# A change to a kernel

A Trainium2 kernel in raw Bass. Each change is traced through the code before it is run; then its result is given, and at the end why.

## The inputs

From the reference program:

~~~python
kernel_name = 'mk_perceiver_d2_seqx_r8_9b854c'
~~~

The reference program's inputs, by name, type and shape:

~~~text
x: float32 [128, 32, 128]
ctx_1024: float32 [128, 257, 128]
mask_1x1xSxS2_fk0: float32 [1, 1, 32, 257]
mask_BxS2_bk0: bool [128, 257]
L0_attn_w_qkv: float32 [128, 3072]
L0_attn_w_out: float32 [1024, 128]
L0_attn_b_out: float32 [128]
L0_ffn_ln1_weight: float32 [128]
L0_ffn_ln1_bias: float32 [128]
L0_ffn_ln2_weight: float32 [128]
L0_ffn_ln2_bias: float32 [128]
L0_ffn_qkv_weight: float32 [192, 128]
L0_ffn_proj_weight: float32 [128, 128]
L0_ffn_router_weight: float32 [128, 8]
L0_ffn_moe_w1: float32 [8, 128, 256]
L0_ffn_moe_w2: float32 [8, 256, 128]
L1_xattn_Wq: float32 [128, 128]
L1_xattn_Wk: float32 [128, 128]
L1_xattn_Wv: float32 [128, 128]
L1_xattn_Wo: float32 [128, 128]
L1_attn_norm_w: float32 [128]
L1_attn_Wq: float32 [128, 1024]
L1_attn_Wkv: float32 [128, 1024]
L1_attn_Wout: float32 [512, 128]
L1_attn_q_gamma: float32 [16, 64]
L1_attn_k_gamma: float32 [8, 64]
L1_ffn_w1s: float32 [128, 512]
L1_ffn_w2s: float32 [128, 512]
L1_ffn_w3s: float32 [512, 128]
L1_ffn_W1: float32 [8, 128, 512]
L1_ffn_W2: float32 [8, 128, 512]
L1_ffn_W3: float32 [8, 512, 128]
L1_ffn_Wg: float32 [128, 8]
~~~

## The kernel

This version passes the check below. Parts that the changes do not touch are left out, as marked.

~~~python
from contextlib import ExitStack
import numpy as np
import concourse.bass as bass
from concourse import mybir
ALU = mybir.AluOpType
ACT = mybir.ActivationFunctionType
F32 = mybir.dt.float32
U8 = mybir.dt.uint8
U32 = mybir.dt.uint32
AX = mybir.AxisListType.X
P = 128
B, S, D = 128, 32, 128
# ... lines 13 to 15 left out
JC = 86
NJ = 3
JR = 96
JP = NJ * JC
# ... lines 20 to 31 left out
def wait(eng, sem, value):
    if isinstance(value, int) and value <= 0:
        return
    eng.wait_ge(sem, value)
def wait_apart(eng, sem, value):
    wait(eng, sem, value)
    if not isinstance(value, int):
        eng.wait_ge(sem, 1)
# ... lines 40 to 50 left out
def warm_up(pe, k, bank, n):
    for _ in range(n):
        pe.matmul(bank[:, :], k.ident[:, :], k.X[:, 0:4, :], start=True, stop=True)
# ... lines 54 to 115 left out
        def sb(name, shape, dt=F32):
            return ctx.enter_context(nc.sbuf_tensor("glu_" + name, shape, dt))
        sems = []
        def sem(name):
            sems.append(ctx.enter_context(nc.semaphore("glu_" + name)))
            return sems[-1]
# ... lines 122 to 170 left out
            def transpose(t, slot):
                pe.wait_ge(normed, t + 1)
                wait(pe, xt_ready, t)
                pe.transpose(pX[:, 0:P], xn[slot % 2][:, :], k.ident[:, :]).then_inc(turned, 1)
# ... lines 175 to 272 left out
            def add(t, slot):
                dve.wait_ge(y_ready, t + 1)
                residual_tile(dve, k, t, pY[:, 0:D], added, 2 * t)
# ... lines 276 to 294 left out
def spread(ap, n):
    return ap.unsqueeze(2).broadcast_to([ap.shape[0], ap.shape[1], n])
def stage_linear_attention(nc, k, wqkv, wout, bout):
    H, DH = 16, 64
    HALF = 8
    W = HALF * DH
    NC = W // P
    SCALE = DH ** -0.5
    with ExitStack() as ctx:
        def sb(name, shape, dt=F32):
            return ctx.enter_context(nc.sbuf_tensor("lin_" + name, shape, dt))
        sems = []
        def sem(name):
            sems.append(ctx.enter_context(nc.semaphore("lin_" + name)))
            return sems[-1]
# ... lines 310 to 316 left out
        qT = [sb(f"q_T{i}", [P, NC, P]) for i in range(2)]
# ... lines 318 to 327 left out
        pQ, pK, pV, pQT = k.bank[0:4]
        pB = k.bank[4:8]
        OC, MC = slice(0, P), slice(P, 2 * P)
        pA, pX, pY = pB[0:2], pB[2], pB[3]
        weights = sem("weights_loaded")
# ... lines 333 to 335 left out
        q_made, k_made, v_made = sem("q_made"), sem("k_made"), sem("v_made")
# ... lines 337 to 340 left out
        v_copied = sem("v_copied")
# ... lines 342 to 356 left out
        def _(pe):
# ... lines 358 to 398 left out
            def o(t, h):
                u = unit(t, h)
                pe.wait_ge(v_copied, u + 1)
# ... lines 402 to 447 left out
        def _(act):
            def x_copy(t, slot):
                act.wait_ge(turned, t + 1)
                wait(act, v_made, 2 * (t - 2) + 2)
                act.activation(xT[slot][:, :], pX[:, MC], ACT.Copy).then_inc(xt_ready, 1)
            def o_copy(t, slot, h):
                act.wait_ge(o_made, unit(t, h) + 1)
                wait(act, y_made, t - 1)
                for b in range(BT):
                    act.activation(oT[slot][:, h, :, S * b:S * b + S], pB[b][:, OC].rearrange("p (c n) -> p c n", n=S),
                                   ACT.Copy).then_inc(o_copied, 1)
            def a_copy(t, h):
                u = unit(t, h)
                wait(act, o_made, u - 1)
                for half in range(2):
                    act.wait_ge(a_made, 2 * u + 1 + half)
                    act.activation(am[h][:, half::2, :], pA[half][:, MC].rearrange("p (g n) -> p g n", n=S),
                                   ACT.Copy).then_inc(a_copied, 1)
            def qt_copy(t, h):
# ... lines 467 to 469 left out
                act.activation(qT[h][:, :, :], pQT[:, :].rearrange("p (c n) -> p c n", n=P), ACT.Copy).then_inc(qt_copied, 1)
            def body(t, slot, first, last):
                if first:
                    x_copy(t, slot)
                for h in range(2):
# ... lines 475 to 482 left out
                    act.wait_ge(v_made, u + 1)
                    wait(act, o_made, u - 1)
                    act.activation(vs[h][:, :], pV[:, :], ACT.Copy, scale=SCALE).then_inc(v_copied, 1)
# ... lines 486 to 499 left out
        def _(pool):
            def k_norm(u, h):
                pool.wait_ge(krec, u + 1)
                k3 = ks[h][:, :, :].rearrange("p c (b n) -> p (c b) n", n=S)
                pool.tensor_tensor(k3, k3, spread(rk[h][:, :], S), ALU.mult).then_inc(knorm, 1)
# ... lines 505 to 521 left out
        def _(dve):
            def norm(t, slot):
                wait(dve, turned, t - 1)
                dve.tensor_scalar(xn[slot][:, :], k.X[:, t, :], k.MV[:, t, 0:1], k.RSTD[:, ts(t, 1)],
                                  ALU.subtract, ALU.mult).then_inc(normed, 1)
            def add(t):
                dve.wait_ge(y_made, t + 1)
                dve.wait_ge(biased, t + 1)
                residual_tile(dve, k, t, pY[:, MC], added, 2 * t)
            def k_sum(u, h):
                dve.wait_ge(kexp, u + 1)
                dve.tensor_reduce(kz[h][:, :], ks[h][:, :, :].rearrange("p c (b n) -> p (c b) n", n=S),
                                  AX, ALU.add).then_inc(ksum, 1)
# ... lines 535 to 537 left out
            def body(t, slot, first, last):
# ... lines 539 to 541 left out
                for h in range(2):
# ... lines 543 to 545 left out
                    dve.tensor_reduce(qm[h][:, :], q3, AX, ALU.max).then_inc(qmax, 1)
# ... lines 547 to 552 left out
                    dve.tensor_tensor(qs[h][:, :, :], q3, spread(qm[h][:, :], DH), ALU.subtract).then_inc(qshift, 1)
                    if h or not first:
                        k_sum(u - 1, 1 - h)
                    dve.wait_ge(k_made, u + 1)
                    k3 = pK[:, :].rearrange("p (c n) -> p c n", n=S)
                    dve.tensor_reduce(km[h][:, :], k3, AX, ALU.max).then_inc(kmax, 1)
# ... lines 559 to 562 left out
                    dve.tensor_tensor(ks[h][:, :, :].rearrange("p c (b n) -> p (c b) n", n=S), k3,
                                      spread(km[h][:, :], S), ALU.subtract).then_inc(kshift, 1)
                    dve.wait_ge(qexp, u + 1)
                    dve.tensor_reduce(qz[h][:, :], qs[h][:, :, :], AX, ALU.add).then_inc(qsum, 1)
# ... lines 567 to 574 left out
def stage_clamped_attention(nc, k, wq, wkv, wout, gamma, normw, causal):
    H, DH = 8, 64
    KH = 4
    NQ, NK = H * DH // P, KH * DH // P
    CLAMP = 50.0
    SCALE = DH ** -0.5
    V1 = DH + 1
    with ExitStack() as ctx:
        def sb(name, shape, dt=F32):
            return ctx.enter_context(nc.sbuf_tensor("gqa_" + name, shape, dt))
        sems = []
        def sem(name):
            sems.append(ctx.enter_context(nc.semaphore("gqa_" + name)))
            return sems[-1]
# ... lines 589 to 603 left out
        qk = [sb(f"qk_unit{i}", [P, (H + KH) * DH]) for i in range(2)]
        qT = [sb(f"q_T{i}", [P, NQ, P]) for i in range(2)]
        kT = [sb(f"k_T{i}", [P, NK, P]) for i in range(2)]
        va = [sb(f"v_ones{i}", [P, KH, V1]) for i in range(2)]
# ... lines 608 to 614 left out
        pQ, pKV, pT0, pT1 = k.bank[0:4]
        pS, pO = k.bank[4:6], k.bank[6:8]
# ... lines 617 to 619 left out
        weights = sem("weights_loaded")
# ... lines 621 to 624 left out
        copied, squared, v_copied = sem("qk_copied"), sem("squared"), sem("v_copied")
        ssum, smin, rnorm, scaled = sem("norm2_done"), sem("norm2_min_done"), sem("rnorm_done"), sem("qk_scaled")
        t_made, qt_copied, kt_copied = sem("qk_transposed"), sem("qT_copied"), sem("kT_copied")
        s_made, tanhed, exped, masked = sem("scores_made"), sem("tanh_done"), sem("exp_done"), sem("p_masked")
        pv_made, recip, onorm, osum = sem("pv_made"), sem("recip_done"), sem("o_normed"), sem("o_summed")
        ot_made, ot_copied, y_made = sem("o_transposed"), sem("oT_copied"), sem("y_made")
# ... lines 631 to 634 left out
        def ago(t, h, n):
            return (t - (n - h + 1) // 2, (h - n) % 2)
# ... lines 637 to 643 left out
        def _(pe):
            def x_transpose(t, slot):
                pe.wait_ge(normed, t + 1)
                wait(pe, tanhed, 2 * t - 2)
                pe.transpose(pS[0][:, XC], xn[slot][:, :], k.ident[:, :]).then_inc(turned, 1)
# ... lines 649 to 652 left out
            def kv(t, slot, h):
                wait(pe, v_copied, unit(t, h))
                pe.matmul(pKV[:, :], xT[slot][:, :], w_kv[:, h, :], start=True, stop=True).then_inc(kv_made, 1)
            def qk_transpose(t, h, turns):
                u = unit(t, h)
                pe.wait_ge(scaled, 2 * u + 2)
                wait(pe, qt_copied, u)
                wait(pe, kt_copied, u)
                wait(pe, ot_copied, turns)
# ... lines 662 to 665 left out
                m.then_inc(t_made, 1)
            def scores(t, h):
                u = unit(t, h)
                pe.wait_ge(qt_copied, u + 1)
                pe.wait_ge(kt_copied, u + 1)
                wait(pe, tanhed, u)
                pe.sem_inc(pe_waited, 1)
                for c in range(NK):
                    for part in range(2):
                        r = slice(DH * part, DH * part + DH)
                        for b in range(BT):
                            n = slice(S * b, S * b + S)
                            m = pe.matmul(pS[part][n, 2 * S * c:2 * S * c + 2 * S], kT[h][r, c, n],
                                          qT[h][r, 2 * c:2 * c + 2, n], start=True, stop=True)
                m.then_inc(s_made, 1)
            def pv(t, h):
                u = unit(t, h)
                pe.wait_ge(masked, u + 1)
                wait(pe, onorm, u)
                pe.sem_inc(pe_waited, 1)
                for part in range(2):
                    for i in range(4):
                        for b in range(BT):
                            n = slice(S * b, S * b + S)
                            m = pe.matmul(pO[part][n, i * V1:(i + 1) * V1], pm[h][n, 4 * part + i, :],
                                          va[h][n, 2 * (i // 2) + part, :], start=True, stop=True)
                m.then_inc(pv_made, 1)
            def o_transpose(t, slot, copies):
                pe.wait_ge(osum, 2 * t + 2)
                pe.wait_ge(qt_copied, copies)
                for c in range(2 * NK):
                    m = pe.transpose(pT0[:, c * P:(c + 1) * P], os_[slot][:, c // NK, 2 * (c % NK):2 * (c % NK) + 2, :],
                                     k.ident[:, :])
                m.then_inc(ot_made, 1)
            def y(t, slot, tanhs):
                pe.wait_ge(ot_copied, t + 1)
# ... lines 702 to 706 left out
            def body(t, slot, first, last):
# ... lines 708 to 711 left out
                third = not isinstance(t, int) or t >= 2
# ... lines 713 to 731 left out
                if last:
# ... lines 733 to 738 left out
                    pv(t, 1)
                    o_transpose(t, slot, u)
# ... lines 741 to 744 left out
        def _(act):
            def x_copy(t, slot):
                act.wait_ge(turned, t + 1)
                wait(act, kv_made, 2 * (t - 2) + 2)
                act.activation(xT[slot][:, :], pS[0][:, XC], ACT.Copy, scale=nw[:, 0:1]).then_inc(xt_ready, 1)
            def kt_copy(t, h):
                u = unit(t, h)
                act.wait_ge(t_made, u + 1)
                wait(act, s_made, u - 1)
                act.activation(kT[h][:, :, :], pT1[:, 0:NK * P].rearrange("p (c n) -> p c n", n=P),
                               ACT.Copy).then_inc(kt_copied, 1)
            def probs(t, h):
                u = unit(t, h)
                act.wait_ge(s_made, u + 1)
                act.activation(th[h][:, :, :], scores_both, ACT.Tanh, scale=1.0 / CLAMP).then_inc(tanhed, 1)
                act.wait_ge(tanhed, u + 1)
                wait(act, masked, u - 1)
                act.activation(ex[h][:, :, :], th[h][:, :, :].rearrange("p k (i q) -> p (k i) q", q=S), ACT.Exp,
                               scale=CLAMP * SCALE).then_inc(exped, 1)
            def o_copy(t, slot):
                act.wait_ge(ot_made, t + 1)
                wait(act, y_made, t - 1)
                act.activation(oT[slot][:, :], pT0[:, :], ACT.Copy).then_inc(ot_copied, 1)
            def body(t, slot, first, last):
# ... lines 769 to 771 left out
                third = not isinstance(t, int) or t >= 2
                for h in range(2):
                    u = unit(t, h)
                    act.wait_ge(q_made, u + 1)
                    wait(act, t_made, u - 1)
                    act.activation(qk[h][:, 0:H * DH], pQ[:, :], ACT.Copy).then_inc(copied, 1)
# ... lines 778 to 780 left out
                    act.activation(qk[h][:, H * DH:], pKV[:, 0:KH * DH], ACT.Copy).then_inc(copied, 1)
                    act.activation(sq[h][:, H * DH:], pKV[:, 0:KH * DH], ACT.Square).then_inc(squared, 1)
                    if h == 0 and third:
                        o_copy(t - 2, slot)
# ... lines 785 to 789 left out
                    act.activation(va[h][:, :, 0:DH], pKV[:, KH * DH:].rearrange("p (g d) -> p g d", d=DH),
                                   ACT.Copy).then_inc(v_copied, 1)
                    if h or not first:
                        kt_copy(*ago(t, h, 1))
                        probs(*ago(t, h, 1))
                if last:
                    o_copy(t - 1, 1 - slot)
                    kt_copy(t, 1)
                    probs(t, 1)
                    o_copy(t, slot)
            steps(act, NT, body)
        @block.gpsimd
        def _(pool):
            def o_sum(t, slot, h):
                u = unit(t, h)
                pool.wait_ge(onorm, u + 1)
                if h == 0:
                    wait(pool, ot_made, t - 1)
# ... lines 808 to 810 left out
            def p_mask(t, h):
# ... lines 812 to 814 left out
                pool.tensor_tensor(pm[h][:, :, :], ex[h][:, :, :], mask[:, :].unsqueeze(1).broadcast_to([P, H, S]),
                                   ALU.mult).then_inc(masked, 1)
            def body(t, slot, first, last):
                if first:
                    pool.wait_ge(weights, 96)
                    for i in range(2):
                        pool.memset(va[i][:, :, DH:V1], 1.0).then_inc(const_set, 1)
                    pool.memset(half_neg[:, :], -0.5).then_inc(const_set, 1)
                    pool.wait_ge(const_set, 3)
                for h in range(2):
                    u = unit(t, h)
                    if not first and not (h == 0 and isinstance(t, int) and t < 2):
                        o_sum(*((t - 1, 1 - slot, 0) if h else (t - 2, slot, 1)))
                    if not first:
                        p_mask(*ago(t, h, 2))
                    pool.wait_ge(smin, u + 1)
                    wait(pool, scaled, 2 * u - 2)
# ... lines 832 to 840 left out
        def _(dve):
            def norm(t, slot):
                wait(dve, turned, t - 1)
                dve.tensor_scalar(xn[slot][:, :], k.X[:, t, :], k.MV[:, t, 0:1], k.RSTD[:, ts(t, 1)],
                                  ALU.subtract, ALU.mult).then_inc(normed, 1)
            def scale(t, h):
# ... lines 847 to 849 left out
                q3 = qk[h][:, 0:H * DH].rearrange("p (g d) -> p g d", d=DH)
                k3 = qk[h][:, H * DH:].rearrange("p (g d) -> p g d", d=DH)
                dve.tensor_tensor(q3, q3, spread(rn[h][:, 0:H], DH), ALU.mult).then_inc(scaled, 1)
                dve.tensor_tensor(k3, k3, spread(rn[h][:, H:H + KH], DH), ALU.mult).then_inc(scaled, 1)
            def qt_copy(t, h):
                u = unit(t, h)
                dve.wait_ge(t_made, u + 1)
                wait(dve, s_made, u - 1)
                dve.tensor_tensor(qT[h][:, :, :], pT0[:, 0:NQ * P].rearrange("p (c n) -> p c n", n=P),
                                  spread(gqk[:, h, :], P), ALU.mult).then_inc(qt_copied, 1)
            def o_norm(t, h):
                u = unit(t, h)
                dve.wait_ge(pv_made, u + 1)
                dve.reciprocal(rs[h][:, :, :], out_both[:, :, :, DH]).then_inc(recip, 1)
                dve.wait_ge(recip, u + 1)
                wait(dve, osum, u - 1)
                dve.tensor_tensor(on[h][:, :, :, :], out_both[:, :, :, 0:DH],
                                  rs[h][:, :, :].unsqueeze(3).broadcast_to([P, 2, 4, DH]), ALU.mult).then_inc(onorm, 1)
            def add(t):
                dve.wait_ge(y_made, t + 1)
                residual_tile(dve, k, t, pS[1][:, YC], added, 2 * t)
            def body(t, slot, first, last):
                third = not isinstance(t, int) or t >= 2
                if first:
# ... lines 874 to 877 left out
                    for i in range(2):
                        dve.tensor_tensor(gqk[:, i, :].rearrange("p (c g) -> p c g", g=2),
                                          gsc[:, i, 0:NQ].rearrange("p (c g) -> p c g", g=2),
                                          spread(gsc[:, i, NQ:NQ + NK], 2), ALU.mult).then_inc(gamma_done, 1)
                    dve.wait_ge(gamma_done, 3)
                    norm(t, slot)
                for h in range(2):
# ... lines 885 to 887 left out
                    if h or not first:
                        scale(*ago(t, h, 1))
                    dve.wait_ge(squared, 2 * u + 2)
                    dve.tensor_reduce(ss[h][:, :], sq[h][:, :].rearrange("p (g d) -> p g d", d=DH), AX,
# ... lines 892 to 895 left out
                    if h and third:
                        add(t - 2)
                    if h or not first:
                        qt_copy(*ago(t, h, 1))
                    if not first:
                        o_norm(*ago(t, h, 2))
                if last:
                    scale(t, 1)
                    qt_copy(t, 1)
                    o_norm(t, 0)
                    add(t - 1)
                    o_norm(t, 1)
                    add(t)
            steps(dve, NT, body)
def stage_hidden(nc, k):
    with ExitStack() as ctx:
# ... lines 912 to 915 left out
        def _(dve):
            def norm(t):
                dve.tensor_scalar(k.HID[:, t, :], k.X[:, t, :], k.MV[:, t, 0:1], k.RSTD[:, ts(t, 1)],
                                  ALU.subtract, ALU.mult).then_inc(normed, 1)
# ... lines 920 to 927 left out
def stage_norm_transpose(nc, k, name, src, affine, router=None):
    with ExitStack() as ctx:
        def sb(nm, shape, dt=F32):
            return ctx.enter_context(nc.sbuf_tensor(f"{name}_{nm}", shape, dt))
        def sem(nm):
            return k.semaphore(f"{name}_{nm}")
# ... lines 934 to 937 left out
        pT, pL = k.bank[0:2], k.bank[2:4]
        loads = [(wb[:, :], affine)] if affine is not None else []
        loads += [(wr[:, :], router)] if router is not None else []
        weights = sem("weights_loaded")
# ... lines 942 to 951 left out
        def _(pe):
# ... lines 953 to 956 left out
            def body(t, slot, first, last):
# ... lines 958 to 961 left out
                pe.transpose(pT[slot][:, 0:P], xn[slot][:, :], k.ident[:, :]).then_inc(turned, 1)
# ... lines 963 to 969 left out
        def _(act):
            def body(t, slot, first, last):
# ... lines 972 to 977 left out
                if affine is not None:
                    act.activation(xT[slot][:, :], pT[slot][:, 0:P], ACT.Identity, bias=wb[:, 1:2],
                                   scale=wb[:, 0:1]).then_inc(copied, 1)
                else:
                    act.activation(xT[slot][:, :], pT[slot][:, 0:P], ACT.Copy).then_inc(copied, 1)
            steps(act, NT, body)
        @block.gpsimd
        def _(pool):
            def body(t, slot, first, last):
                wait_apart(pool, copied, t + 1)
                pool.tensor_copy(k.LT[:, t, :], xT[slot][:, :]).then_inc(kept, 1)
            steps(pool, NT, body)
        @block.vector
        def _(dve):
            def norm(t, slot):
                wait(dve, turned, t - 1)
                dve.tensor_scalar(xn[slot][:, :], src[:, t, :], k.MV[:, t, 0:1], k.RSTD[:, ts(t, 1)],
                                  ALU.subtract, ALU.mult).then_inc(normed, 1)
            def keep_logits(t, slot):
                wait_apart(dve, l_made, t + 1)
                dve.tensor_copy(k.LG[:, t, :], pL[slot][:, 0:8]).then_inc(l_copied, 1)
            def body(t, slot, first, last):
                if first:
                    norm(t, slot)
                if not last:
                    norm(t + 1, 1 - slot)
                if router is not None and not first:
                    keep_logits(t - 1, 1 - slot)
                if router is not None and last:
                    keep_logits(t, slot)
            steps(dve, NT, body)
def stage_batch_attention(nc, k, wq, wkr, wv, head_diag, causal_add):
    G, QH, HD = 4, 4, 8
    V1 = HD + 1
    SCALE = HD ** -0.5
    with ExitStack() as ctx:
        def sb(name, shape, dt=F32):
            return ctx.enter_context(nc.sbuf_tensor("bat_" + name, shape, dt))
        sems = []
        def sem(name):
# ... lines 1018 to 1027 stand in the diff
        mx = [sb(f"max{g}", [P, QH]) for g in range(G)]
# ... lines 1029 to 1051 stand in the diff
                             (cadd[:, :], causal_add)):
                sp.dma_start(dst, src).then_inc(weights, 16)
            sp.wait_ge(weights, 80)
        @block.tensor
        def _(pe):
# ... lines 1057 to 1081 stand in the diff
                for i in range(QH):
                    o = (g * QH + i) * V1
# ... lines 1084 to 1188 stand in the diff
                dve.reciprocal(rs[:, :], o3[:, :, HD]).then_inc(recip, 1)
                dve.wait_ge(recip, s + 1)
                wait(dve, ot_made, s)
                dve.tensor_tensor(ao[:, :, :], o3[:, :, 0:HD], spread(rs[:, :], HD), ALU.mult).then_inc(o_normed, 1)
# ... lines 1193 to 1211 stand in the diff
def stage_projection(nc, k, wproj):
    with ExitStack() as ctx:
        def sb(name, shape, dt=F32):
            return ctx.enter_context(nc.sbuf_tensor("prj_" + name, shape, dt))
        def sem(name):
            return k.semaphore("prj_" + name)
        w = sb("w", [P, D])
        at = [sb(f"o_T{i}", [P, P]) for i in range(2)]
        pY = k.bank[0:2]
        weights, staged, made, chain, summed = (sem(n) for n in (
            "weights_loaded", "o_staged", "made", "chain", "x_summed"))
        block = ctx.enter_context(nc.Block())
        @block.sync
        def _(sp):
            sp.dma_start(w[:, :], wproj).then_inc(weights, 16)
            sp.wait_ge(weights, 16)
        @block.scalar
        def _(act):
            def body(t, slot, first, last):
                wait_apart(act, made, t - 1)
                act.activation(at[slot][:, :], k.AT[:, t, :], ACT.Copy).then_inc(staged, 1)
            steps(act, NT, body)
        @block.tensor
        def _(pe):
            def body(t, slot, first, last):
                if first:
                    pe.wait_ge(weights, 16)
                pe.wait_ge(staged, t + 1)
                wait(pe, chain, 2 * (t - 2) + 1)
                pe.matmul(pY[slot][:, 0:D], at[slot][:, :], w[:, :], start=True, stop=True).then_inc(made, 1)
            steps(pe, NT, body)
        @block.vector
        def _(dve):
            def body(t, slot, first, last):
                dve.wait_ge(made, t + 1)
                dve.tensor_tensor(k.HID[:, t, :], k.HID[:, t, :], pY[slot][:, 0:D], ALU.add).then_inc(chain, 1)
                wait_apart(dve, chain, 2 * t + 1)
# ... lines 1249 to 1256 left out
def first_of(dve, link, tmp, onehot, values, top, down):
    link(dve.tensor_tensor(tmp, values, spread(top, 8), ALU.is_equal))
    link(dve.tensor_tensor(tmp, tmp, down.unsqueeze(1).broadcast_to([P, NT, 8]), ALU.mult))
    link(dve.tensor_reduce(top, tmp, AX, ALU.max))
    link(dve.tensor_tensor(onehot, tmp, spread(top, 8), ALU.is_equal))
def stage_route_two(nc, k, earlier, countdown):
    E = 8
    CAP = -(-(B * S * 2 * 5) // (E * 4))
    with ExitStack() as ctx:
        def sb(name, shape, dt=F32):
            return ctx.enter_context(nc.sbuf_tensor("top2_" + name, shape, dt))
        def sem(name):
            return k.semaphore("top2_" + name)
# ... lines 1270 to 1275 left out
        pR, pC = k.bank[0], k.bank[1]
        weights, ones_set, chain, exped, sel_ready, ranked = (sem(n) for n in (
            "weights_loaded", "ones_set", "chain", "exp_done", "selected_ready", "ranks_made"))
# ... lines 1279 to 1286 left out
        def _(pool):
            pool.memset(ones[:, :], 1.0).then_inc(ones_set, 1)
# ... lines 1289 to 1293 left out
        def _(pe):
            pe.wait_ge(weights, 32)
            pe.wait_ge(ones_set, 1)
# ... lines 1297 to 1300 left out
        def _(dve):
# ... lines 1302 to 1307 left out
            link(dve.tensor_reduce(top[:, :], k.LG[:, :, :], AX, ALU.max))
            dve.tensor_tensor(pr[:, :, :], k.LG[:, :, :], spread(top[:, :], E), ALU.subtract).then_inc(shifted, 1)
            dve.wait_ge(exped, 1)
            link(dve.tensor_reduce(tot[:, :], pr[:, :, :], AX, ALU.add))
            link(dve.reciprocal(tot[:, :], tot[:, :]))
            link(dve.tensor_tensor(pr[:, :, :], pr[:, :, :], spread(tot[:, :], E), ALU.mult))
            link(dve.tensor_reduce(top[:, :], pr[:, :, :], AX, ALU.max))
# ... lines 1315 to 1318 left out
            link(dve.tensor_reduce(top2[:, :], k.COMB[:, :, :], AX, ALU.max))
# ... lines 1320 to 1324 left out
            link(dve.tensor_tensor(pr[:, :, :], pr[:, :, :], spread(tot[:, :], E), ALU.mult))
# ... lines 1326 to 1333 left out
            link(dve.tensor_tensor(tmp[:, :, :], acc[a][:, :, :], pC[:, 0:NT * E].rearrange("p (t e) -> p t e", e=E),
                                   ALU.subtract))
# ... lines 1336 to 1339 left out
def stage_experts_two(nc, k, w1d, w2d):
# ... lines 1341 to 1344 left out
    with ExitStack() as ctx:
        def sb(name, shape, dt=F32):
            return ctx.enter_context(nc.sbuf_tensor("moe_" + name, shape, dt))
        sems = []
        def sem(name):
            sems.append(ctx.enter_context(nc.semaphore("moe_" + name)))
            return sems[-1]
# ... lines 1352 to 1354 left out
        pH = (k.bank[0:2], k.bank[2:4])
        pY = k.bank[4:6]
        weights = sem("weights_loaded")
# ... lines 1358 to 1424 left out
def stage_route_one(nc, k, earlier, countdown, counts):
    E = 8
    with ExitStack() as ctx:
        def sb(name, shape, dt=F32):
            return ctx.enter_context(nc.sbuf_tensor("top1_" + name, shape, dt))
        def sem(name):
            return k.semaphore("top1_" + name)
# ... lines 1432 to 1439 left out
        pR, pC = k.bank[0], k.bank[1]
        weights, chain, ones_set, sel_ready, ranked, rows = (sem(n) for n in (
            "weights_loaded", "chain", "ones_set", "selected_ready", "ranks_made", "rows_normed"))
# ... lines 1443 to 1450 left out
        def _(pool):
            pool.memset(ones[:, :], 1.0).then_inc(ones_set, 1)
            for t in range(NT):
                pool.tensor_scalar(k.XN[:, t, :], k.X[:, t, :], k.MV[:, t, 0:1], k.RSTD[:, t:t + 1],
                                   ALU.subtract, ALU.mult).then_inc(rows, 1)
        @block.tensor
        def _(pe):
            pe.wait_ge(weights, 48)
            pe.wait_ge(ones_set, 1)
# ... lines 1460 to 1463 left out
        def _(dve):
# ... lines 1465 to 1470 left out
            link(dve.tensor_reduce(top[:, :], k.LG[:, :, :], AX, ALU.max))
# ... lines 1472 to 1483 left out
            link(dve.tensor_tensor(full[:, :, :], spread(need[:, :], NT),
                                   at[:, 0:NT].unsqueeze(1).broadcast_to([P, E, NT]), ALU.is_gt))
            link(dve.tensor_reduce(ends[0][:, :], full[:, :, :], AX, ALU.add))
# ... lines 1487 to 1505 left out
def stage_shared_expert(nc, k, w1d, w2d, w3d, expert_weights, xs):
# ... lines 1507 to 1510 left out
    with ExitStack() as ctx:
        def sb(name, shape, dt=F32):
            return ctx.enter_context(nc.sbuf_tensor("glx_" + name, shape, dt))
        sems = []
        def sem(name):
            sems.append(ctx.enter_context(nc.semaphore("glx_" + name)))
            return sems[-1]
# ... lines 1518 to 1523 left out
        weights = sem("weights_loaded")
# ... lines 1525 to 1614 left out
            def add(b, par, e):
                ye = E * b + e
                dve.wait_ge(y_made, NF * ye + NF)
                for i in range(TB):
                    t = b * TB + i
                    y = pY[(par + e) % 2][:, i * D:(i + 1) * D]
                    if e:
                        dve.wait_ge(added, TB * (ye - 1) + i + 1)
                    if e < E - 1:
                        dve.scalar_tensor_tensor(out=k.X[:, t, :], in0=y, scalar=k.COMB[:, t, e:e + 1],
                                                 in1=k.X[:, t, :], op0=ALU.mult, op1=ALU.add).then_inc(added, 1)
                    else:
                        dve.tensor_tensor(k.X[:, t, :], k.X[:, t, :], y, ALU.add).then_inc(added, 1)
# ... lines 1628 to 1639 left out
def stage_slot_tiles(nc, k, w1, w2, w3, xs, ys):
# ... lines 1641 to 1643 left out
    with ExitStack() as ctx:
        def sb(name, shape, dt=F32):
            return ctx.enter_context(nc.sbuf_tensor("slt_" + name, shape, dt))
        sems = []
        def sem(name):
            sems.append(ctx.enter_context(nc.semaphore("slt_" + name)))
            return sems[-1]
# ... lines 1651 to 1654 left out
        pT, pA, pB, pG, pY = k.bank[0:2], k.bank[2:4], k.bank[4:6], k.bank[6], k.bank[7]
# ... lines 1656 to 1681 left out
        def _(pe):
            def expert(t):
                return pe.value_load(k.TE[0:1, ts(t, 1)], min_val=0, max_val=7)
            def transpose(t, slot):
                pe.wait_ge(landed[slot], 16 * (t // WAYS + 1) if isinstance(t, int) else
                           16 * ((t - slot) // WAYS + 1))
                wait(pe, xt_ready, t - 1)
                pe.transpose(pT[slot % 2][:, 0:P], xr[slot][:, :], k.ident[:, :]).then_inc(turned, 1)
# ... lines 1690 to 1727 left out
        def _(act):
            def x_copy(t, slot):
                act.wait_ge(turned, t + 1)
                wait(act, h_made, 2 * (t - 1))
                act.activation(xT[slot % 2][:, :], pT[slot % 2][:, 0:P], ACT.Copy).then_inc(xt_ready, 1)
            def y_copy(t, slot):
# ... lines 1734 to 1736 left out
                act.activation(yo[slot % 2][:, :], pY[:, 0:D], ACT.Copy).then_inc(y_copied, 1)
# ... lines 1738 to 1783 left out
def stage_cross_attention(nc, k, d):
    G, QH, HD = 4, 4, 8
    PADDED = 1e9
    with ExitStack() as ctx:
        def sb(name, shape, dt=F32):
            return ctx.enter_context(nc.sbuf_tensor("xat_" + name, shape, dt))
        sems = []
        def sem(name):
            sems.append(ctx.enter_context(nc.semaphore("xat_" + name)))
            return sems[-1]
# ... lines 1794 to 1797 left out
        hdiag = sb("head_in_group", [P, QH])
# ... lines 1799 to 1812 left out
        va = [sb(f"v{i}", [JC, NJ, P]) for i in range(2)]
        sx = [[sb(f"scores{i}_{g}", [P, JP]) for g in range(G)] for i in range(2)]
# ... lines 1815 to 1820 left out
        pS, pK, ring = k.bank[0:4], k.bank[4], k.bank[5:8]
        RC, OC = slice(0, P), slice(P, 2 * P)
        weights, const_set, wo_ready = sem("weights_loaded"), sem("constants_set"), sem("w_out_masked")
# ... lines 1824 to 1829 left out
        k_made, k_ready = sem("k_made"), sem("k_ready")
        v_made, v_copied = sem("v_made"), sem("v_copied")
        s_made, s_masked, s_exp = sem("scores_made"), sem("scores_masked"), sem("exp_done")
        t_made, pa_copied, pd_copied = sem("p_transposed"), sem("pT_copied_by_act"), sem("pT_copied_by_dve")
# ... lines 1834 to 1844 left out
        def ago(t, slot, j, n):
            return (t, slot, j - n) if j >= n else (t - 1, 1 - slot, j - n + BT)
# ... lines 1847 to 1849 left out
        def _(sp):
            for dst, name in loads:
                sp.dma_start(dst[tuple(slice(None) for _ in dst.shape)], d["xat_" + name]).then_inc(weights, 16)
# ... lines 1853 to 1861 left out
        def _(pe):
            def scores(t, slot, j):
                u = BT * t + j
                pe.wait_ge(k_ready, 2 * u + 2)
                pe.wait_ge(q_spread, t + 1)
                wait(pe, s_masked, G * u)
                for part, keys in enumerate((kc, ks)):
                    for g in range(G):
                        r = slice(32 * g, 32 * g + 32)
                        m = pe.matmul(pS[g][:, 0:J], qb[slot][r, part, j, :, :], keys[j % 2][r, :],
                                      start=(part == 0), stop=(part == 1))
                        if part:
                            m.then_inc(s_made, 1)
# ... lines 1875 to 1915 left out
            def p_transpose(t, slot, j, g, at):
                n = G * (BT * t + j) + g
                pe.wait_ge(s_exp, n + 1)
                dst = unit_bank(*at)
                for c in range(NJ):
                    m = pe.transpose(dst[0:JC, c * P:(c + 1) * P], sx[j % 2][g][:, c * JC:(c + 1) * JC], k.ident[:, :])
                m.then_inc(t_made, 1)
# ... lines 1923 to 1997 left out
        def _(act):
# ... lines 1999 to 2002 left out
            def v_copy(t, slot, j, at):
                u = BT * t + j
                act.wait_ge(v_made, u + 1)
                wait(act, no_made, u - 1)
                act.activation(va[j % 2][:, :, :], unit_bank(*at)[0:JC, 0:NJ * P].rearrange("p (c f) -> p c f", f=P),
                               ACT.Copy).then_inc(v_copied, 1)
            def exp(t, slot, j, g):
                u = BT * t + j
                act.wait_ge(s_masked, G * u + g + 1)
                if g == 0:
                    wait(act, recip, u - 1)
                act.activation(sx[j % 2][g][:, 0:J], sx[j % 2][g][:, 0:J], ACT.Exp, bias=mn[j % 2][g][:, 0:1], scale=-1.0,
                               accum_out=sm[j % 2][:, g:g + 1]).then_inc(s_exp, 1)
# ... lines 2016 to 2021 left out
            def t_copy(t, slot, j, g, at):
                u = BT * t + j
                act.wait_ge(t_made, G * u + g + 1)
                wait(act, no_made, u - 1)
                act.activation(pt[j % 2][g][:, :], unit_bank(*at)[0:JC, 0:NJ * P], ACT.Copy).then_inc(pa_copied, 1)
# ... lines 2027 to 2104 left out
        def _(dve):
# ... lines 2106 to 2130 left out
            def t_copy(t, slot, j, g, at):
                u = BT * t + j
                dve.wait_ge(t_made, G * u + g + 1)
                wait(dve, no_made, u - 1)
                dve.tensor_copy(pt[j % 2][g][:, :], unit_bank(*at)[0:JC, 0:NJ * P]).then_inc(pd_copied, 1)
# ... lines 2136 to 2145 left out
            def add(t, at):
                dve.wait_ge(y_made, t + 1)
                residual_tile(dve, k, t, unit_bank(*at)[:, 0:P], added, 2 * t)
# ... lines 2149 to 2192 left out
        def sb(name, shape, dt=F32):
            return ctx.enter_context(nc.sbuf_tensor(name, shape, dt))
        k.psum = ctx.enter_context(nc.psum_tensor("bank", [P, 8, 512], F32))
        k.bank = [k.psum[:, i, :] for i in range(8)]
# ... lines 2197 to 2203 left out
        k.ident = sb("ident", [P, P])
# ... lines 2205 to 2327 left out
~~~

## The check

Each version is built for the chip and then run in the instruction-level simulator with its race detector on. The run must end, and the outputs must be finite and agree with the reference within bounds. A version can fail by a data race, a semaphore race, a deadlock, NaN or inf, wrong values, a read of memory that it has not written, or a refusal by the build. The simulator fills memory that was never written with NaN and refuses most reads of bytes that still belong to an earlier tile.

## Change 1, to the kernel above

~~~diff
--- before.py
+++ after.py
@@ -1018,10 +1018,10 @@
             sems.append(ctx.enter_context(nc.semaphore("bat_" + name)))
             return sems[-1]
         w_q, w_k, w_v = sb("w_q", [P, P]), sb("w_k", [P, P]), sb("w_v", [P, G * HD])
-        hdiag = sb("head_diag", [P, QH])
+        hdiag, hscaled = sb("head_diag", [P, QH]), sb("head_diag_scaled", [P, QH])
         cadd = sb("causal_add", [P, P])
         ls = [sb(f"ln_s{i}", [P, P]) for i in range(2)]
-        qT = [sb(f"q_T{i}", [P, G, P]) for i in range(2)]
+        qk = [sb(f"qk_T{i}", [P, 2, P]) for i in range(2)]
         kb = [sb(f"k_blocks{i}", [P, QH, P]) for i in range(2)]
         va = [sb(f"v_ones{i}", [P, G, V1]) for i in range(2)]
         sx = [sb(f"scores{g}", [P, QH, P]) for g in range(G)]
@@ -1029,23 +1029,21 @@
         pt = [sb(f"p_T{g}", [P, QH * P]) for g in range(G)]
         rs = sb("rsum", [P, G * QH])
         ao = sb("o", [P, G * QH, HD])
-        pF, pK, pS0, pS1, pT0, pT1, pO, pM = k.bank
-        pS, pT = (pS0, pS1), (pT0, pT1)
+        pS, pT, pO, pF = k.bank[0:4], k.bank[4:6], k.bank[6], k.bank[7]
+        QKC, VC, MC = slice(0, 2 * P), slice(2 * P, 2 * P + G * HD), slice(3 * P, 4 * P)
         ALLT = k.LT[:, :, :].rearrange("p t (b s) -> p (t b) s", s=S)
         ALLA = k.AT[:, :, :].rearrange("p t (b s) -> p (t b) s", s=S)
-        weights, ones_set = sem("weights_loaded"), sem("ones_set")
-        staged = sem("ln_staged")
-        k_made, v_made = sem("k_made"), sem("v_made")
-        q_copied, v_copied, k_spread = sem("q_copied"), sem("v_copied"), sem("k_spread")
+        weights, ones_set, scaled = sem("weights_loaded"), sem("ones_set"), sem("head_diag_scaled")
+        staged, f_made = sem("ln_staged"), sem("qkv_made")
+        qk_copied, v_copied, k_spread = sem("qk_copied"), sem("v_copied"), sem("k_spread")
         s_made, s_added, s_max, s_shifted, s_exp = (sem(n) for n in (
             "scores_made", "scores_masked", "max_done", "scores_shifted", "exp_done"))
         t_made, t_copied, pv_made = sem("p_transposed"), sem("pT_copied"), sem("pv_made")
         recip, o_normed, ot_made, ot_copied = sem("recip_done"), sem("o_normed"), sem("o_transposed"), sem("oT_copied")
         ctx.callback(clear_semaphores, nc, sems)
         block = ctx.enter_context(nc.Block())
-        def ago(s, g, n):
-            d = g - n
-            return (s + d // G, d % G, G * s + d)
+        def third(s):
+            return not isinstance(s, int) or s >= 2
         @block.sync
         def _(sp):
             for dst, src in ((w_q[:, :], wq), (w_k[:, :], wkr), (w_v[:, :], wv), (hdiag[:, :], head_diag),
@@ -1057,25 +1055,26 @@
             def front(s, slot):
                 pe.wait_ge(staged, s + 1)
                 wait(pe, v_copied, s)
+                wait(pe, ot_copied, s - 2)
                 pe.matmul(pF[:, 0:P], w_q[:, :], ls[slot][:, :], start=True, stop=True)
-                pe.matmul(pF[:, P:P + G * HD], ls[slot][:, :], w_v[:, :], start=True, stop=True).then_inc(v_made, 1)
-                wait(pe, k_spread, s)
-                pe.matmul(pK[:, 0:P], w_k[:, :], ls[slot][:, :], start=True, stop=True).then_inc(k_made, 1)
-            def scores(s, slot, g):
+                pe.matmul(pF[:, P:2 * P], w_k[:, :], ls[slot][:, :], start=True, stop=True)
+                pe.matmul(pF[:, VC], ls[slot][:, :], w_v[:, :], start=True, stop=True).then_inc(f_made, 1)
+            def scores(s, slot):
+                pe.wait_ge(k_spread, s + 1)
+                wait(pe, s_added, G * s)
+                for g in range(G):
+                    r = slice(32 * g, 32 * g + 32)
+                    pe.matmul(pS[g][:, :], qk[slot][r, 0, :], kb[slot][r, :, :], start=True, stop=True)\
+                        .then_inc(s_made, 1)
+            def p_transpose(s, g):
                 n = G * s + g
-                pe.wait_ge(q_copied, G * (s + 1))
-                pe.wait_ge(k_spread, s + 1)
-                wait(pe, s_added, n - 1)
-                pe.matmul(pS[g % 2][:, :], qT[slot][:, g, :], kb[slot][:, :, :], start=True, stop=True)\
-                    .then_inc(s_made, 1)
-            def p_transpose(g, n):
                 pe.wait_ge(s_exp, n + 1)
                 wait(pe, t_copied, n - 1)
                 for i in range(QH):
                     m = pe.transpose(pT[g % 2][:, i * P:(i + 1) * P], sx[g][:, i, :], k.ident[:, :])
                 m.then_inc(t_made, 1)
-            def pv(s, g, n, slot):
-                pe.wait_ge(t_copied, n + 1)
+            def pv(s, slot, g):
+                pe.wait_ge(t_copied, G * s + g + 1)
                 pe.wait_ge(v_copied, s + 1)
                 if g == 0:
                     wait(pe, o_normed, s)
@@ -1084,105 +1083,140 @@
                     m = pe.matmul(pO[:, o:o + V1], pt[g][:, i * P:(i + 1) * P], va[slot][:, g, :],
                                   start=True, stop=True)
                 m.then_inc(pv_made, 1)
-            def o_transpose(s):
+            def o_transpose(s, fronts):
                 pe.wait_ge(o_normed, s + 1)
                 wait(pe, ot_copied, s)
-                pe.transpose(pM[:, 0:P], ao[:, :, :], k.ident[:, :]).then_inc(ot_made, 1)
+                pe.wait_ge(v_copied, fronts)
+                pe.transpose(pF[:, MC], ao[:, :, :], k.ident[:, :]).then_inc(ot_made, 1)
             def body(s, slot, first, last):
                 if first:
-                    warm_up(pe, k, pM, 4)
+                    warm_up(pe, k, pO, 4)
                     pe.wait_ge(weights, 80)
-                    pe.wait_ge(ones_set, 4)
+                    pe.wait_ge(ones_set, 2)
                     front(s, slot)
-                for g in range(G):
-                    scores(s, slot, g)
-                    if first:
-                        warm_up(pe, k, pM, 2)
-                    if not (first and g < 2):
-                        _, g2, n2 = ago(s, g, 2)
-                        p_transpose(g2, n2)
-                    if not (first and g < 3):
-                        s3, g3, n3 = ago(s, g, 3)
-                        pv(s3, g3, n3, slot if g == 3 else 1 - slot)
-                    if g == 1 and not last:
-                        front(s + 1, 1 - slot)
-                    if g == 3 and not first:
-                        o_transpose(s - 1)
+                scores(s, slot)
+                if first:
+                    warm_up(pe, k, pO, 6)
+                else:
+                    pv(s - 1, 1 - slot, 0)
+                    if third(s):
+                        o_transpose(s - 2, s + 1)
+                    p_transpose(s - 1, 2)
+                    pv(s - 1, 1 - slot, 1)
+                if not last:
+                    front(s + 1, 1 - slot)
+                if not first:
+                    p_transpose(s - 1, 3)
+                    pv(s - 1, 1 - slot, 2)
+                p_transpose(s, 0)
+                if not first:
+                    pv(s - 1, 1 - slot, 3)
+                p_transpose(s, 1)
                 if last:
-                    for g in range(2, 4):
-                        p_transpose(g, G * s + g)
-                    for g in range(1, 4):
-                        pv(s, g, G * s + g, slot)
-                    o_transpose(s)
+                    pv(s, slot, 0)
+                    o_transpose(s - 1, s + 1)
+                    p_transpose(s, 2)
+                    pv(s, slot, 1)
+                    p_transpose(s, 3)
+                    pv(s, slot, 2)
+                    pv(s, slot, 3)
+                    o_transpose(s, s + 1)
             steps(pe, S, body)
         @block.scalar
         def _(act):
             def front(s, slot):
-                act.wait_ge(v_made, s + 1)
+                act.wait_ge(f_made, s + 1)
                 wait(act, s_made, G * (s - 1))
-                for g in range(G):
-                    r = slice(32 * g, 32 * g + 32)
-                    act.activation(qT[slot][r, g, :], pF[r, 0:P], ACT.Copy, scale=SCALE).then_inc(q_copied, 1)
+                wait(act, k_spread, s - 1)
+                act.activation(qk[slot][:, :, :], pF[:, QKC].rearrange("p (w n) -> p w n", n=P),
+                               ACT.Copy).then_inc(qk_copied, 1)
+            def v_copy(s, slot):
                 wait(act, pv_made, G * (s - 1))
-                act.activation(va[slot][:, :, 0:HD], pF[:, P:P + G * HD].rearrange("p (g d) -> p g d", d=HD),
+                act.activation(va[slot][:, :, 0:HD], pF[:, VC].rearrange("p (g d) -> p g d", d=HD),
                                ACT.Copy).then_inc(v_copied, 1)
-            def exp(g, n):
-                act.wait_ge(s_shifted, n + 1)
+            def exp(s, g):
+                act.wait_ge(s_shifted, G * s + g + 1)
                 act.activation(sx[g][:, :, :], sx[g][:, :, :], ACT.Exp).then_inc(s_exp, 1)
-            def t_copy(g, n):
+            def t_copy(s, g):
+                n = G * s + g
                 act.wait_ge(t_made, n + 1)
                 wait(act, pv_made, n - 3)
                 act.activation(pt[g][:, :], pT[g % 2][:, :], ACT.Copy).then_inc(t_copied, 1)
             def o_copy(s):
                 wait_apart(act, ot_made, s + 1)
-                act.activation(ALLA[:, :, s], pM[:, 0:P], ACT.Copy).then_inc(ot_copied, 1)
+                act.activation(ALLA[:, :, s], pF[:, MC], ACT.Copy).then_inc(ot_copied, 1)
             def body(s, slot, first, last):
                 if first:
-                    act.wait_ge(ones_set, 4)
+                    act.wait_ge(ones_set, 2)
                     front(s, slot)
-                for g in range(G):
-                    if not (first and g < 1):
-                        _, g1, n1 = ago(s, g, 1)
-                        exp(g1, n1)
-                    if not (first and g < 2):
-                        _, g2, n2 = ago(s, g, 2)
-                        t_copy(g2, n2)
-                    if g == 2 and not last:
-                        front(s + 1, 1 - slot)
-                    if g == 3 and not first:
-                        o_copy(s - 1)
+                    v_copy(s, slot)
+                else:
+                    t_copy(s - 1, 1)
+                    v_copy(s, slot)
+                    exp(s - 1, 2)
+                    exp(s - 1, 3)
+                    if third(s):
+                        o_copy(s - 2)
+                    t_copy(s - 1, 2)
+                exp(s, 0)
+                if not last:
+                    front(s + 1, 1 - slot)
+                if not first:
+                    t_copy(s - 1, 3)
+                exp(s, 1)
+                t_copy(s, 0)
                 if last:
-                    exp(3, G * s + 3)
-                    t_copy(2, G * s + 2)
-                    t_copy(3, G * s + 3)
+                    t_copy(s, 1)
+                    exp(s, 2)
+                    exp(s, 3)
+                    o_copy(s - 1)
+                    t_copy(s, 2)
+                    t_copy(s, 3)
                     o_copy(s)
             steps(act, S, body)
         @block.gpsimd
         def _(pool):
             def stage(s, slot):
-                wait_apart(pool, k_made, s - 1)
+                wait_apart(pool, f_made, s - 1)
                 pool.tensor_copy(ls[slot][:, :], ALLT[:, :, s]).then_inc(staged, 1)
+            def spread_k(s, slot):
+                pool.wait_ge(qk_copied, s + 1)
+                wait(pool, s_made, G * (s - 1))
+                pool.tensor_tensor(kb[slot][:, :, :], qk[slot][:, 1, :].unsqueeze(1).broadcast_to([P, QH, P]),
+                                   spread(hscaled[:, :], P), ALU.mult).then_inc(k_spread, 1)
+            def shift(s, g):
+                pool.wait_ge(s_max, G * s + g + 1)
+                pool.tensor_tensor(sx[g][:, :, :], sx[g][:, :, :], spread(mx[g][:, :], P),
+                                   ALU.subtract).then_inc(s_shifted, 1)
             def body(s, slot, first, last):
                 if first:
+                    stage(s, slot)
                     for i in range(2):
                         pool.memset(va[i][:, :, HD:V1], 1.0).then_inc(ones_set, 1)
-                        pool.memset(qT[i][:, :, :], 0.0).then_inc(ones_set, 1)
-                    stage(s, slot)
-                for g in range(G):
-                    n = G * s + g
-                    pool.wait_ge(s_max, n + 1)
-                    pool.tensor_tensor(sx[g][:, :, :], sx[g][:, :, :], spread(mx[g][:, :], P),
-                                       ALU.subtract).then_inc(s_shifted, 1)
-                    if g == 0 and not last:
-                        stage(s + 1, 1 - slot)
+                    pool.wait_ge(weights, 80)
+                    pool.tensor_scalar(hscaled[:, :], hdiag[:, :], SCALE, 0.0, ALU.mult, ALU.add).then_inc(scaled, 1)
+                    pool.wait_ge(scaled, 1)
+                    spread_k(s, slot)
+                if not last:
+                    stage(s + 1, 1 - slot)
+                shift(s, 0)
+                shift(s, 1)
+                if not last:
+                    spread_k(s + 1, 1 - slot)
+                shift(s, 2)
+                shift(s, 3)
             steps(pool, S, body)
         @block.vector
         def _(dve):
-            def spread_k(s, slot):
-                dve.wait_ge(k_made, s + 1)
-                wait(dve, s_made, G * (s - 1))
-                dve.tensor_tensor(kb[slot][:, :, :], pK[:, 0:P].unsqueeze(1).broadcast_to([P, QH, P]),
-                                  spread(hdiag[:, :], P), ALU.mult).then_inc(k_spread, 1)
+            def add(s, g):
+                n = G * s + g
+                dve.wait_ge(s_made, n + 1)
+                wait(dve, t_made, n - 3)
+                dve.tensor_tensor(sx[g][:, :, :], pS[g][:, :].rearrange("p (i n) -> p i n", n=P),
+                                  cadd[:, :].unsqueeze(1).broadcast_to([P, QH, P]), ALU.add).then_inc(s_added, 1)
+            def largest(s, g):
+                dve.wait_ge(s_added, G * s + g + 1)
+                dve.tensor_reduce(mx[g][:, :], sx[g][:, :, :], AX, ALU.max).then_inc(s_max, 1)
             def o_norm(s):
                 dve.wait_ge(pv_made, G * s + G)
                 o3 = pO[:, 0:G * QH * V1].rearrange("p (g d) -> p g d", d=V1)
@@ -1193,19 +1227,16 @@
             def body(s, slot, first, last):
                 if first:
                     dve.wait_ge(weights, 80)
-                    spread_k(s, slot)
-                for g in range(G):
-                    n = G * s + g
-                    dve.wait_ge(s_made, n + 1)
-                    wait(dve, t_made, n - 3)
-                    dve.tensor_tensor(sx[g][:, :, :], pS[g % 2][:, :].rearrange("p (i n) -> p i n", n=P),
-                                      cadd[:, :].unsqueeze(1).broadcast_to([P, QH, P]), ALU.add).then_inc(s_added, 1)
-                    dve.wait_ge(s_added, n + 1)
-                    dve.tensor_reduce(mx[g][:, :], sx[g][:, :, :], AX, ALU.max).then_inc(s_max, 1)
-                    if g == 2 and not first:
-                        o_norm(s - 1)
-                    if g == 2 and not last:
-                        spread_k(s + 1, 1 - slot)
+                add(s, 0)
+                largest(s, 0)
+                add(s, 1)
+                largest(s, 1)
+                add(s, 2)
+                add(s, 3)
+                largest(s, 2)
+                largest(s, 3)
+                if not first:
+                    o_norm(s - 1)
                 if last:
                     o_norm(s)
             steps(dve, S, body)
~~~

### Trace

1. Hunks in order.
 - Buffers: `hscaled` [P, QH] is new; `qT` [P, G, P] gives way to `qk` [P, 2, P], two slots.
 - Banks: `pS` 0–3, `pT` 4–5, `pO` 6, `pF` 7. `pF` holds q|k in columns 0–255, v in 256–287 and the o transpose (`MC`) in 384–511.
 - Semaphores: `f_made`, `qk_copied` and `scaled` replace `k_made`, `v_made` and `q_copied`.
 - PE: three matmuls per front, row-group scores, a reordered body.
 - ACT: one q|k copy, a separate `v_copy`, a reordered body.
 - Pool: `spread_k` arrives from DVE, with the `hscaled` set-up.
 - DVE: `add` and `largest` split; `o_norm` last.

2. Does the score value survive the loss of the zeroed `qT`? Before, head group g used 128 rows, of which all but 32g..32g+31 were zero. Now `qk[slot][r, 0, :]` against `kb[slot][r, :, :]` contracts exactly those 32 rows. Output is 128 partitions by 512 fp32, one whole bank. SCALE moves from the q copy into `hscaled`, so it is still applied once. Same product.

3. Are the operands legal? The moving operand is [32, 4·128], the stationary 32 by 128, both starting at 0, 32, 64 or 96. The four row tiles write four different banks, and the Trainium skill's PSUM page restricts row tiles only within one bank. GpSimd reads `qk`, `hscaled`, `hdiag`, `sx` and `mx`, all SBUF; the copy out of `pF` is on ACT. `hdiag` is read after `pool.wait_ge(weights, 80)`, and `hscaled` after `pool.wait_ge(scaled, 1)`. SBUF use falls, and the semaphore count remains the same.

4. `pF` is the shared bank: can PE write it while ACT reads another column range? `front(s+1)` waits `v_copied` ≥ s+1 and `ot_copied` ≥ s-1. The first says `v_copy(s)` is over. The q|k copy is covered too, since earlier `scores(s)` waited `k_spread` ≥ s+1, and `spread_k(s)` waited `qk_copied` ≥ s+1. The second says `o_copy(s-2)` is over, and `o_transpose(s-2)` is the latest transpose issued by then. In the other direction, `o_transpose(s-2, s+1)` waits `v_copied` ≥ s+1, so front s is fully read, and front s+1 comes later on PE. At s=2 the numbers are 3 for `v_copied`, then 1 for `ot_copied`. The tail passes s+1 = 32, all fronts read. No overlap in either direction. Each `start=True` clears bits, not data, and nothing accumulates across these writes.

5. Slot reuse.
 - `ls`: `stage(s)` waits `f_made` ≥ s-1, meaning front s-2 is done; the increment sits on the last of the three matmuls, which complete in order.
 - `qk`: ACT waits `s_made` ≥ 4(s-1) and `k_spread` ≥ s-1, both readers of s-2.
 - `kb`: `spread_k(s)` waits `s_made` ≥ 4(s-1).
 - `va`: `v_copy(s)` waits `pv_made` ≥ 4(s-1); its ones columns precede through `ones_set` ≥ 2.
 - `pt[g]`: `pv_made` ≥ n-3 is pv n-4.
 - `sx[g]`: `add` waits `t_made` ≥ 4s+g-3, exactly `p_transpose(s-1, g)`.
 - `mx[g]`: that same chain passes through the shift that read it.

6. Remaining banks. `scores(s)` waits `s_added` ≥ 4s, so all four banks were read. `p_transpose` n waits `t_copied` ≥ n-1, the copy of n-2 in the same bank. `pv(s, ·, 0)` waits `o_normed` ≥ s before writing `pO`. The warm-ups write `pO` only in the first body, before any pv. `o_norm(s-1)` waits `ot_made` ≥ s-1, so `ao` has been read by `o_transpose(s-2)`.

7. Do counted semaphores rise in index order after the reordering? ACT exponentials run (s-1,2), (s-1,3), (s,0), (s,1). ACT copies run (s-1,1), (s-1,2), (s-1,3), (s,0). PE transposes run (s-1,2), (s-1,3), (s,0), (s,1), and pv runs 0 to 3 of s-1. DVE adds and maxima each run 0 to 3. Every count matches its index.

8. Cycle search, first trip. Pool stages 0, fills the ones, makes `hscaled` and then waits `qk_copied` 1. PE front 0 needs `staged` 1, and ACT front 0 follows it. Pool spreads and stages 1; scores 0 run; DVE and Pool make shifts 0 and 1. ACT `exp(0,0)`, then `front(1)`, which PE issues once `v_copied` is 1. Pool's `spread_k(1)` follows, then shifts 2 and 3. `t_copy(0,0)` needs `p_transpose(0,0)`, whose exponential came earlier. Trip 1 skips the o work on both PE and ACT.

9. Middle trip, s=5. PE: scores need `k_spread` 6, made during Pool trip 4. `pv(4,0)` needs `t_copied` 17, made in ACT trip 4. `o_transpose(3)` needs `v_copied` 6; ACT reaches `v_copy(5)` after `t_copy(4,1)`, and its `pv_made` 16 came in PE trip 4. `p_transpose(4,2)` needs `s_exp` 19, placed before `o_copy(3)` on ACT. `front(6)` needs `ot_copied` 4, which `o_copy(3)` supplies. ACT `exp(5,0)` needs `shift(5,0)`, which Pool places before `spread_k(6)`, so ACT `front(6)` and `spread_k(6)` do not wait on each other. DVE `add(5,3)` needs `t_made` 20, the transpose after `front(6)` on PE, which needs only stage 6 and the copies above. `p_transpose(5,0)` needs `t_copied` 19; `pv(4,3)` needs 20, from `t_copy(4,3)` after ACT front 6. `o_norm(4)` then gets `pv_made` 20. No cycle closes.

10. Last trip, s=31. `pv(31,0)` needs `o_normed` 31, from `o_norm(30)` after pv 124. `o_transpose(30)` needs `ot_copied` 30, already given by `o_copy(29)`. ACT's tail runs `t_copy(31,1)`, exps 2 and 3, `o_copy(30)`, then copies 2 and 3. `p_transpose(31,3)` needs `t_copied` 126, from `t_copy(31,1)`. `o_norm(31)` sees 128, and the final transpose and copy finish.

11. Does `third` match the loop? `steps` is left out, but the clamped stage's printed `third` is the same expression around `o_copy(t - 2, slot)`, so dynamic trips begin no earlier than 2 there. Moving accesses into `ALLT` and `ALLA` retain `wait_apart`.

12. Forecast: no fault stands after the trace. The riskiest new access is the o transpose into bank 7 beside the q|k|v copies, closed by `pe.wait_ge(v_copied, fronts)` together with `wait(pe, ot_copied, s - 2)`. A pass is expected.

Verdict before the run: it passes the check (chance of passing: 90 in 100).

### Result

The version passed the check. It also gave the right result on a Trainium2 chip.

## Why change 1 passed

A near version deadlocked:

~~~text
DeadlockException: Deadlock detected!
simulate(): machine quiescent with 12 timeline(s) still parked — deadlock:
  Core 0: PE waits for ACT, ACT waits for PE.
  The program has branches, so an instruction said to be still to come may never run.
  Core 0: PE is stuck at I-4106 (EventSemaphore, just before kernel.py:1083): bat_pT_copied (Sem185) is 3 and must be >= 4. ACT I-4498 (Activation, kernel.py:1143) would add 1, but comes 1 instruction after I-4496, where ACT is stuck; 20 more instructions would add to it.
[cut]
~~~

From that version to this one:

~~~diff
--- before.py
+++ after.py
@@ -1131,4 +1131,5 @@
                 act.activation(qk[slot][:, :, :], pF[:, QKC].rearrange("p (w n) -> p w n", n=P),
                                ACT.Copy).then_inc(qk_copied, 1)
+            def v_copy(s, slot):
                 wait(act, pv_made, G * (s - 1))
                 act.activation(va[slot][:, :, 0:HD], pF[:, VC].rearrange("p (g d) -> p g d", d=HD),
@@ -1149,6 +1150,8 @@
                     act.wait_ge(ones_set, 2)
                     front(s, slot)
+                    v_copy(s, slot)
                 else:
                     t_copy(s - 1, 1)
+                    v_copy(s, slot)
                     exp(s - 1, 2)
                     exp(s - 1, 3)
~~~

The fronts already ran a trip ahead before the change; the change moves ACT's earlier within its trip. On ACT, `front(s + 1, 1 - slot)` now runs before `t_copy(s - 1, 3)`, so nothing inside `front` may depend on that copy. The v copy does. Its `wait(act, pv_made, G * (s - 1))`, called with s+1, asks for all four `pv` of s-1. The last of these needs `t_copied` 4s, which only `t_copy(s - 1, 3)` supplies.

The near version left that wait inside `front`. In trip 1, `front(2)` therefore asks `pv_made` ≥ 4. PE's `pv(0, 3)` asks `t_copied` ≥ 4, and ACT reaches `t_copy(0, 3)` only after `front(2)`. The message agrees: `bat_pT_copied` "is 3 and must be >= 4", and I-4498 stands behind I-4496, where ACT is stuck. The printed part does not name ACT's wait, but `pv_made` is the only wait that the repair moves, and PE has by then issued all that the other waits of `front(2)` and `t_copy(0, 3)` ask of it.

The line `def v_copy(s, slot):` moves the wait out. The call after `t_copy(s - 1, 1)` in the next trip places it behind every copy it needs. The deciding rule comes from the code: a queue must not wait for an increment that its own later instruction has to enable. The PE side is consistent: `front(s + 1)` waits `v_copied` ≥ s+1, and `v_copy(s)` precedes it on ACT.

The trace in hindsight. Step 9 decided it: it places `v_copy(5)` after `t_copy(4,1)` with `pv_made` 16 from PE trip 4, which is exactly the dependence the near version broke, and it follows `t_copied` 20 to `t_copy(4,3)` after ACT front 6. It did not say that the split of `v_copy` from `front` is what frees that copy; step 12 instead named the shared bank 7 as the riskiest access, and its two closing waits are real. Step 11 rested on the left-out `steps`, supported by the same `third` expression in another stage. The passing run leaves no deadlock in that loop as built, and the right result on the chip agrees.

To carry over. When a producer is moved earlier on an in-order queue, check each wait inside it against the increments that the same queue issues later in that trip, and split off any copy whose buffer-reuse wait reaches past them.
